# A change to a kernel

A Trainium2 kernel in raw Bass. Each change is traced through the code before it is run; then its result is given, and at the end why.

## The inputs

The reference program's inputs, by name, type and shape:

~~~text
x: float32 [6250, 128]
src: int32 [200000]
dst: int32 [200000]
L0_gnn_kernel: float32 [256, 128]
L0_gnn_bias: float32 [128]
L1_gnn_Wq: float32 [128, 128]
L1_gnn_bq: float32 [128]
L1_gnn_Wk: float32 [128, 128]
L1_gnn_bk: float32 [128]
L1_gnn_Wv: float32 [128, 128]
L1_gnn_bv: float32 [128]
L1_gnn_gamma: float32 [128]
L1_gnn_beta: float32 [128]
~~~

## The kernel

This version passes the check below. Parts that the changes do not touch are left out, as marked.

~~~python
from contextlib import ExitStack
import numpy as np
import concourse.bass as bass
from concourse import mybir
P = 128
FP32 = mybir.dt.float32
BF16 = mybir.dt.bfloat16
FP16 = mybir.dt.float16
I32 = mybir.dt.int32
ALU = mybir.AluOpType
ACT = mybir.ActivationFunctionType
AX = mybir.AxisListType
N_NODES = 6250
N_EDGES = 200000
D = 128
HEADS = 8
HEAD_DIM = D // HEADS
W = D + HEADS
# ... lines 19 to 26 left out
CHUNKS = -(-COLS // T)
# ... lines 28 to 37 left out
G = 3
# ... lines 39 to 47 left out
GSEMS = 18
# ... lines 49 to 54 left out
TILES = (N_EDGES + BINS * (P - 1)) // P
# ... lines 56 to 59 left out
GROUPS = -(-TILES // G)
TT = 13
SLOT_TILES = TT * P
assert GROUPS * G <= SLOT_TILES and slot_tiles(0) + 1 <= P
assert SLOT_TILES - N_EDGES // P <= P
REGS = 24
RING1 = 12
LANES = 2
LAG1 = 4
NT = 4
NODE_STEPS = -(-BINS // NT)
class Count:
    def __init__(self, sem):
        self.sem, self.n = sem, 0
    def inc(self, ins, by=1):
        ins.then_inc(self.sem, by)
        self.n += by
        return self.n
def build(nc, x, src, dst, k0, b0, wq, bq, wk, bk, wv, bv, gamma, beta, out):
# ... lines 79 to 82 left out
    def sem(name):
        return nc.semaphore(name).__enter__()
    def after(v, c, n=None):
        v.wait_ge(c.sem, c.n if n is None else n)
# ... lines 87 to 96 left out
    bank = [nc.psum_tensor(f"bank{i}", [P, 512], FP32).__enter__() for i in range(8)]
    ident = sb("ident", [P, P], FP32)
# ... lines 99 to 101 left out
    stats = sb("stats", [P, BINS, 6], FP32)
# ... lines 103 to 108 left out
    acc = sb("acc", [P, BINS, W], FP32)
# ... lines 110 to 119 left out
    earlier = sbp(sorting, "earlier", [P, P], FP16)
# ... lines 121 to 156 left out
    with ExitStack() as phase:
# ... lines 158 to 267 left out
        s_g = [sem(f"s_g{i}") for i in range(GSEMS)]
# ... lines 269 to 281 left out
        step0 = [sum(len(pieces(tiles_of(i), PB)) for i in range(k)) for k in range(CHUNKS + 1)]
        bins_of = pieces(BINS, RB)
        share = lambda i, n: bins_of[i * RANK_GROUPS // n:(i + 1) * RANK_GROUPS // n] if i < n else []
        group0 = [sum(groups0(i) for i in range(k)) for k in range(CHUNKS + 1)]
        tile0 = [sum(slot_tiles(i) for i in range(k)) for k in range(CHUNKS + 1)]
        added = [sum(cuts0(i) for i in range(k)) + g * G for k in range(CHUNKS) for g in range(groups0(k))]
        lots_of = lambda k: pieces(slot_tiles(k), GLOT)
        lot0 = [sum(len(lots_of(i)) for i in range(k)) for k in range(CHUNKS + 1)]
        lot_size = [b - a for k in range(CHUNKS) for a, b in lots_of(k)]
        arrived = lambda n: 16 * sum(lot_size[n % GSEMS:n + 1:GSEMS])
# ... lines 292 to 300 left out
        first_ranks = [(4 + i, bins_of[a:b]) for i, (a, b) in enumerate(pieces(RANK_GROUPS, 3))]
        beside = list(range(4 + len(first_ranks), 8 + len(first_ranks)))
        NEXT = beside[-1] + 1
        assert NEXT + step0[1] >= PAIRS + 5
# ... lines 305 to 308 left out
        with nc.Block() as block:
# ... lines 310 to 389 left out
            def _(g):
# ... lines 391 to 394 left out
                c_pool.inc(g.memset(ident[:, :], 0.0))
                c_pool.inc(g.memset(ones_b[:, :], 1.0))
                after(g, c_pool)
                c_pool.inc(g.affine_select(out=ident[:, :], in_=ident[:, :], compare_op=ALU.not_equal,
# ... lines 399 to 402 left out
                c_pool.inc(g.memset(acc[:, :, D:W0], 1.0))
# ... lines 404 to 408 left out
                assert c_pool.n == CONSTS
# ... lines 410 to 432 left out
                assert c_pool.n == WITH_B0
# ... lines 434 to 452 left out
                c.inc(g.tensor_copy(identb[:, :], ident[:, :]))
# ... lines 454 to 475 left out
                for k in range(CHUNKS):
                    g.wait_ge(s_dst, k + 1)
                    for m, (a, b) in enumerate(lots_of(k)):
# ... lines 479 to 482 left out
                        for t in range(a, b):
                            g.indirect_dma_start(out=got[:, (tile0[k] + t) % RING0, :], out_offset=None, in_=hk_d,
                                                 in_offset=bass.IndirectOffsetOnAxis(dst0[:, k % 2, t:t + 1], 0))\
                             .then_inc(s_g[(lot0[k] + m) % GSEMS], 16)
# ... lines 487 to 490 left out
                for i, (a, b) in enumerate(quads):
# ... lines 492 to 497 left out
            def _(v):
# ... lines 499 to 507 left out
                def payloads(a, b):
                    c.inc(v.tensor_scalar(out=tmp_i[:, a:b], in0=dst_e[:, a:b], scalar1=10, scalar2=None,
                                          op0=ALU.arith_shift_right))
                    c.inc(v.tensor_scalar(out=src_i[:, a:b], in0=src_i[:, a:b], scalar1=8.0, scalar2=8.0,
                                          op0=ALU.mult, op1=ALU.add))
# ... lines 513 to 515 left out
                    c.inc(v.tensor_tensor(out=halves[:, a:b, 1], in0=src_i[:, a:b], in1=tmp_i[:, a:b], op=ALU.add))
# ... lines 517 to 544 left out
                def bases(k):
# ... lines 546 to 550 left out
                    v.tensor_scalar(out=base_i[:, 0:m], in0=bank[2][0:BINS, 0:m], scalar1=lbs[:, k:k + 1],
                                    scalar2=None, op0=ALU.add).then_inc(s_pread, 1)
# ... lines 553 to 571 left out
                def digits(k, beside=()):
# ... lines 573 to 581 left out
                    c.inc(v.tensor_scalar(out=pos_i[:, 0:m], in0=pos[:, 0:m], scalar1=float(-BIG), scalar2=None,
                                          op0=ALU.add))
# ... lines 584 to 609 left out
                def values(q):
                    k, a, b = steps[q]
                    if a % OB == 0:
                        payloads_by_block(q)
                    if q >= 2:
                        v.wait_ge(s_plc, q - 1)
                    v.tensor_tensor(out=oh_t[:, q % 2, 0:b - a, :],
                                    in0=lanes_at.unsqueeze(1).to_broadcast([P, b - a, P]),
                                    in1=dig[:, 0, a:b].unsqueeze(2).to_broadcast([P, b - a, P]),
                                    op=ALU.is_equal).then_inc(s_val, 1)
                    shape = [P, BLK, JS, b - a]
                    v.tensor_tensor(
                        out=val[:, q % 2, :, :, 0:b - a],
                        in0=by_block[:, :, a % OB:a % OB + b - a].unsqueeze(2).to_broadcast(shape),
                        in1=oh_j[:, :, a:b].unsqueeze(1).to_broadcast(shape), op=ALU.mult).then_inc(s_val, 1)
                def slots(k):
                    v.wait_ge(s_low, k + 1)
                    after(v, c)
                    v.scalar_tensor_tensor(out=vv[:, :], in0=bank[4][:, P:2 * P], scalar=1024.0, in1=low[:, :],
                                           op0=ALU.mult, op1=ALU.add).then_inc(s_v, 1)
# ... lines 630 to 634 left out
                def incidences(k):
                    after(v, c)
                    c.inc(v.tensor_scalar(out=te_i[:, :], in0=lb[:, k, 1:BINS], scalar1=float(P - 1), scalar2=None,
                                          op0=ALU.add))
# ... lines 639 to 647 left out
                    c.inc(v.tensor_scalar(out=te[:, :], in0=te_i[:, :], scalar1=-1.0, scalar2=0.0,
                                          op0=ALU.add, op1=ALU.max))
# ... lines 650 to 665 left out
                    c.inc(v.tensor_reduce(out=cuts[:, :], in_=cmp[:, :, :], axis=AX.X, op=ALU.add))
                    after(v, c)
                    c.inc(v.tensor_scalar(out=lohi[:, :], in0=cuts[:, :], scalar1=tcol[:, 0:1], scalar2=None,
                                          op0=ALU.add))
# ... lines 670 to 676 left out
                def runs(k):
# ... lines 678 to 687 left out
                    v.tensor_tensor(out=run_row[:, k % 2, 1, :], in0=cum[0:1, :], in1=bin_at[0:1, :], op=ALU.add)\
                     .then_inc(s_runs, 1)
                    v.wait_ge(s_runs, k + 1)
                    c.inc(v.tensor_tensor(out=cum[:, :], in0=cum[:, :], in1=nb[:, :], op=ALU.add))
                def rows_of_slots(k):
                    v.wait_ge(s_vTs, k + 1)
                    v.wait_ge(s_bins, k + 1)
                    c.inc(v.tensor_scalar(out=binT[:, :, :].rearrange("p w j -> p (w j)"), in0=bank[2][:, 384:384 + P],
                                          scalar1=tcol_less[:, 0:1], scalar2=256.0, op0=ALU.add, op1=ALU.mult))
# ... lines 697 to 703 left out
                def cut_rows(k):
# ... lines 705 to 707 left out
                    c.inc(v.tensor_scalar(out=slot_f[:, :], in0=bank[2][0:1, 192:192 + INC],
                                          scalar1=float(tile0[k] % RING0), scalar2=None, op0=ALU.add))
# ... lines 710 to 715 left out
                def add(k, g):
# ... lines 717 to 725 left out
                    for i in range(members(k, g)):
                        if u or i:
                            v.wait_ge(s_a0, added[u] + i)
                        o = acc[:, bass.ds(regs[0][(i0 + i) % REGS], 1), 0:W0].rearrange("p a b -> p (a b)")
                        v.tensor_tensor(out=o, in0=o, in1=total0(u)[:, i * W0:(i + 1) * W0], op=ALU.add)\
                         .then_inc(s_a0, 1)
                def split_rest(u):
# ... lines 733 to 736 left out
                    v.scalar_tensor_tensor(out=rest[:, u % 4, 0:m, :], in0=acc[:, 2 * u:2 * u + m, 0:D], scalar=0.5,
# ... lines 738 to 742 left out
                def bin_tables():
                    v.wait_ge(s_rank, RANK_GROUPS * CHUNKS)
                    after(v, c)
                    v.tensor_tensor(out=end_row[:, :], in0=cum[0:1, :], in1=bin_at[0:1, :], op=ALU.add)\
                     .then_inc(s_ends, 1)
                    c.inc(v.tensor_scalar(out=tl_i[:, :], in0=cum[:, :], scalar1=float(P - 1), scalar2=None,
                                          op0=ALU.add))
# ... lines 750 to 756 left out
                    c.inc(v.tensor_tensor_scan(out=tend[:, :], data0=ones_t[:, :], data1=tl[:, :], initial=0.0,
                                               op0=ALU.mult, op1=ALU.add))
                    c.inc(v.tensor_scalar(out=step_b[:, :], in0=tl[:, :], scalar1=-1.0, scalar2=float(CAPT),
                                          op0=ALU.mult, op1=ALU.add))
# ... lines 761 to 765 left out
                    c.inc(v.tensor_reduce(out=bt_f[:, :], in_=reach[:, :, 0:BINS - 1], axis=AX.X, op=ALU.add))
# ... lines 767 to 771 left out
                    c.inc(v.tensor_reduce(out=moved[:, :], in_=reach[:, :, :], axis=AX.X, op=ALU.add))
                    after(v, c)
                    v.tensor_tensor(out=nat_row[:, :], in0=moved[:, :], in1=tile_id[:, :], op=ALU.add)\
                     .then_inc(s_nrow, 1)
                def normalise(i):
                    n0, n1 = x_lots[i]
                    v.wait_ge(s_x[i], 32 if n1 == BINS else 16)
                    for n in range(n0, n1):
                        c.inc(v.bn_stats(out=stats[:, n, :], in_=xs0[:, n, :]))
                    after(v, c)
                    for n in range(n0, n1):
                        c.inc(v.bn_aggr(out=mv[:, n, :], in_=stats[:, n, :]))
                    after(v, c)
                    v.tensor_scalar(out=rstd[:, n0:n1], in0=mv[:, n0:n1, 1], scalar1=1e-5, scalar2=None, op0=ALU.add)\
                     .then_inc(s_var0, 1)
                def scale(i):
                    n0, n1 = x_lots[i]
                    v.wait_ge(s_root0, i + 1)
                    c.inc(v.reciprocal(out=rstd[:, n0:n1], in_=rstd[:, n0:n1]))
                    after(v, c)
                    v.scalar_tensor_tensor(out=nbias[:, n0:n1], in0=mv[:, n0:n1, 0], scalar=-1.0, in1=rstd[:, n0:n1],
                                           op0=ALU.mult, op1=ALU.mult).then_inc(s_ln0, 1)
# ... lines 794 to 804 left out
                scale(0)
# ... lines 806 to 808 left out
                scale(1)
                pair(3)
                normalise(2)
                scale(2)
# ... lines 813 to 820 left out
                values(0)
                for i in range(step0[1]):
                    if i + 1 < step0[1]:
                        values(i + 1)
# ... lines 825 to 841 left out
                values(step0[1])
                groups = [(i, g) for i in range(CHUNKS) for g in range(groups0(i))]
                for k in range(1, CHUNKS + 1):
                    n = len(pieces(tiles_of(k), PB)) if k < CHUNKS else 0
                    for g in range(turn_groups(k)):
                        if g < groups0(k - 1) and group0[k - 1] + g >= LAG0:
                            add(*groups[group0[k - 1] + g - LAG0])
                        for i in step_at(g, n):
                            if i and k + 1 < CHUNKS:
                                ranks(k + 1, share(i - 1, n - 1))
                            if i < n - 1:
                                values(step0[k] + i + 1)
                            elif k + 1 < CHUNKS:
                                digits(k + 1)
                                values(step0[k] + i + 1)
# ... lines 857 to 874 left out
                for k, g in groups[-LAG0:]:
                    add(k, g)
            @block.tensor
            def _(t):
# ... lines 879 to 932 left out
                def turn(k):
                    t.wait_ge(s_v, k + 1)
                    t.wait_ge(s_pread, min(k + 3, CHUNKS) if k else 1)
                    t.transpose(bank[2][:, 256:256 + P], vv[:, :], ident[:, :]).then_inc(s_vt, 1)
                def cut(k):
                    t.wait_ge(s_inc, k + 1)
                    t.matmul(bank[2][:, 0:INC], binT[:, :, :].rearrange("p w j -> p (w j)"), pick[:, :],
                             start=True, stop=False)
                    t.matmul(bank[2][:, 0:INC], rT[:, :], pick[:, :], start=False, stop=True)
                    t.matmul(bank[2][0:1, 192:192 + INC], tcol_b[:, :], pick[:, :], start=True, stop=True)\
                     .then_inc(s_x0, 1)
                regs = {}
                def sums(k, g):
# ... lines 946 to 962 left out
                    if m < len(lots_of(k)):
                        n = lot0[k] + m
                        t.wait_ge(s_g[n % GSEMS], arrived(n))
# ... lines 966 to 975 left out
                def pair(u):
                    if u < PAIRS:
# ... lines 978 to 980 left out
                        for i in range(len(nodes(u))):
                            ins = t.transpose(bank[5 + u % 2 * 2][:, i * P:(i + 1) * P], hn[:, u % 2, i, :], ident[:, :])
# ... lines 983 to 994 left out
                for i in range(3):
                    ins = t.transpose(bank[7][:, i * P:(i + 1) * P], wn[:, i, :], ident[:, :])
# ... lines 997 to 1015 left out
                cut(0)
# ... lines 1017 to 1023 left out
                for k in range(1, CHUNKS + 1):
                    n = len(pieces(tiles_of(k), PB)) if k < CHUNKS else 0
                    for g in range(turn_groups(k)):
# ... lines 1027 to 1042 left out
                        if n and g == stage_at(n, 2):
                            cut(k)
            @block.scalar
            def _(a):
                def counts_down(k):
# ... lines 1048 to 1050 left out
                    a.activation(cnt_b[0:m, :], bank[2][0:m, 0:BINS], ACT.Copy).then_inc(s_cntb, 1)
                def low_half(k):
                    a.wait_ge(s_plc, step0[k + 1])
                    a.wait_ge(s_v, k)
                    a.activation(low[:, :], bank[4][:, 0:P], ACT.Copy).then_inc(s_low, 1)
                def keep(k):
# ... lines 1057 to 1059 left out
                    a.activation(vT[:, k, :].rearrange("p (j w) -> p w j", w=BLK),
                                 bank[2][:, 256:256 + P].rearrange("p (w j) -> p w j", j=JS), ACT.Copy).then_inc(s_vTs, 1)
                def hot(k, g):
# ... lines 1063 to 1067 left out
                    for i in range(members(k, g)):
                        n = g * G + i
                        ins = a.activation(away[:, u % 2, i, :], iota1[:, :], ACT.Abs, scale=1.0,
# ... lines 1071 to 1075 left out
                    a.activation(oh0[:, u % OHR, :, :], away[:, u % 2, :, :], ACT.Relu, scale=-1.0, bias=1.0)\
                     .then_inc(s_oh0, 1)
                def pair(u):
                    if u < PAIRS:
                        if u >= 2:
                            a.wait_ge(s_tr0, u - 1)
                        for i, n in enumerate(nodes(u)):
                            ins = a.activation(hn[:, u % 2, i, :], xs0[:, n, :], ACT.Relu, scale=rstd[:, n:n + 1],
                                               bias=nbias[:, n:n + 1])
                        ins.then_inc(s_hn, 1)
                    if 0 <= u - 1 < PAIRS:
# ... lines 1087 to 1091 left out
                        a.activation(hT[:, w % 2, 0:m, :],
                                     bank[5 + w % 2 * 2][:, 0:m * P].rearrange("p (a b) -> p a b", b=P),
                                     ACT.Copy).then_inc(s_hT0, 1)
                    if 0 <= u - 2 < PAIRS:
# ... lines 1096 to 1102 left out
                        a.activation(own_s[:, w % OWN, 0:m, :], own, ACT.Copy).then_inc(s_oc, 1)
                        if 2 * w % LOT == 0 and 2 * w >= 2 * LOT:
                            a.wait_ge(s_hkw, 16 * (2 * w // LOT - 1))
                        a.activation(acc[:, 2 * w:2 * w + m, 0:D], hk, ACT.Copy, scale=2.0)
                        a.activation(hk3[:, 2 * w % (2 * LOT):2 * w % (2 * LOT) + m, 0:D], hk, ACT.Copy)\
                         .then_inc(s_hi, 1)
                    if 0 <= u - 4 < PAIRS:
# ... lines 1110 to 1112 left out
                        a.activation(hk3[:, 2 * w % (2 * LOT):2 * w % (2 * LOT) + m, D:2 * D],
                                     rest[:, w % 4, 0:m, :], ACT.Copy).then_inc(s_mid, 1)
# ... lines 1115 to 1118 left out
                a.dma_start(k0_s[:, :, :], k0.rearrange("(t p) f -> p t f", p=P)).then_inc(s_wl, 16)
                a.dma_start(b0_b[:, :], b0.rearrange("(a n) -> a n", a=1).to_broadcast([P, D])).then_inc(s_wl, 16)
                for i, w in enumerate((wq, wk, wv)):
# ... lines 1122 to 1134 left out
                a.activation(wT[:, :, :], bank[7][:, 0:3 * P].rearrange("p (a b) -> p a b", b=P), ACT.Copy)\
# ... lines 1136 to 1167 left out
    hs = sb("hs", [P, BINS, D], FP32)
# ... lines 1169 to 1176 left out
    nt = lambda k: min(NT, BINS - k * NT)
    cut = lambda k: slice(k * NT, k * NT + nt(k))
    with ExitStack() as phase:
        rc = sbp(phase, "rc", [P, BINS], FP32)
        upd = sbp(phase, "upd", [P, 2, NT, D], FP32)
        eps = sbp(phase, "eps", [P, 1], FP32)
        none = sbp(phase, "none", [P, NT], FP32)
        hT1 = sbp(phase, "hT1", [P, 2, NT * P], FP32)
        new_kv = sbp(phase, "new_kv", [P, 4, NT, 2 * D], FP32)
# ... lines 1186 to 1195 left out
        x_pieces = [(0, 1), (1, 3), (3, 6), (6, 9), (9, NODE_STEPS)]
# ... lines 1197 to 1213 left out
        with nc.Block() as block:
            @block.vector
            def _(v):
                c = Count(sem("s_v4"))
                def update(k):
                    m = nt(k)
                    for i, (p, q) in enumerate(x_pieces):
                        if k == p:
                            v.wait_ge(s_x2[i], 32 if q < NODE_STEPS else 48)
                    for i in range(m):
                        n = k * NT + i
                        ins = v.scalar_tensor_tensor(out=upd[:, k % 2, i, :], in0=acc[:, n, 0:D],
                                                     scalar=rc[:, n:n + 1], in1=hs[:, n, :],
                                                     op0=ALU.mult, op1=ALU.add)
                    ins.then_inc(s_x1, 1)
                    v.wait_ge(s_x1, k + 1)
                    c.inc(v.scalar_tensor_tensor(out=xs[:, cut(k), :], in0=upd[:, k % 2, 0:m, :], scalar=0.0,
                                                 in1=xs[:, cut(k), :], op0=ALU.max, op1=ALU.add))
                    after(v, c)
                    for n in range(k * NT, k * NT + m):
                        c.inc(v.bn_stats(out=stats[:, n, :], in_=xs[:, n, :]))
                    after(v, c)
                    for n in range(k * NT, k * NT + m):
                        ins = v.bn_aggr(out=mv[:, n, :], in_=stats[:, n, :])
                    ins.then_inc(s_var1, 1)
                def scale(k):
                    v.wait_ge(s_root1, k + 1)
                    c.inc(v.reciprocal(out=rstd[:, cut(k)], in_=rstd[:, cut(k)]))
                    c.inc(v.tensor_tensor(out=nbias[:, cut(k)], in0=none[:, 0:nt(k)], in1=mv[:, cut(k), 0],
                                          op=ALU.subtract))
                    after(v, c)
                    v.tensor_tensor(out=nbias[:, cut(k)], in0=nbias[:, cut(k)], in1=rstd[:, cut(k)], op=ALU.mult)\
                     .then_inc(s_ln1, 1)
# ... lines 1247 to 1265 left out
                c.inc(v.reciprocal(out=rc[:, :], in_=acc[:, :, D]))
                after(v, c)
                for i, (a, b) in enumerate(quads):
# ... lines 1269 to 1275 left out
                for k in range(NODE_STEPS + 1):
                    for lag, stage in ((0, update), (1, scale)):
                        if 0 <= k - lag < NODE_STEPS:
# ... lines 1279 to 1281 left out
            def _(g):
                c = Count(sem("s_gmid"))
                def clear(k):
                    g.wait_ge(s_x1, k + 1)
                    c.inc(g.memset(acc[:, cut(k), 0:D], 0.0))
                    c.inc(g.memset(acc[:, cut(k), D:W], 1e-8))
# ... lines 1288 to 1313 left out
                def plus_beta(k):
                    g.wait_ge(s_h1, k + 1)
                    c.inc(g.tensor_tensor(out=xs[:, cut(k), :], in0=xs[:, cut(k), :],
                                          in1=bet[:, :].unsqueeze(1).to_broadcast([P, nt(k), D]), op=ALU.add))
                bias_rows()
                for k in range(NODE_STEPS + 3):
                    for lag, stage in ((0, clear), (3, plus_beta)):
                        if 0 <= k - lag < NODE_STEPS:
# ... lines 1322 to 1324 left out
            def _(t):
                def turn(k):
# ... lines 1327 to 1329 left out
                    for i in range(nt(k)):
                        ins = t.transpose(bank[k % 2][:, i * P:(i + 1) * P], hs[:, k * NT + i, :], ident[:, :])
                    ins.then_inc(s_t1, 1)
                def project(k):
                    t.wait_ge(s_e1, k + 1)
                    for i in range(nt(k)):
                        n = k * NT + i
# ... lines 1337 to 1340 left out
                        t.matmul(bank[2 + n % 6][:, 0:3 * D], hT1[:, k % 2, i * P:(i + 1) * P],
                                 wT[:, :, :].rearrange("p a b -> p (a b)"), start=True, stop=False)
                        t.matmul(bank[2 + n % 6][:, 0:3 * D], pick_b[:, :], b_rows[:, :, :].rearrange("p a b -> p (a b)"),
                                 start=False, stop=True).then_inc(s_mm1, 1)
                for i, (a, b) in enumerate(quads):
                    t.wait_ge(s_nat[i], 16 * (b - a))
                    for j in range(a, b):
                        ins = t.transpose(bank[2 + i][:, (j - a) * P:(j - a + 1) * P], nat[:, j, :], ident[:, :])
                    ins.then_inc(s_natT, 1)
                for k in range(NODE_STEPS + 1):
                    if k < NODE_STEPS:
                        turn(k)
                    if k:
                        project(k - 1)
            @block.scalar
            def _(a):
                def root(k):
                    a.wait_ge(s_var1, k + 1)
                    a.activation(rstd[:, cut(k)], mv[:, cut(k), 1], ACT.Sqrt, bias=eps[:, 0:1]).then_inc(s_root1, 1)
                def normal(k):
                    a.wait_ge(s_ln1, k + 1)
                    for n in range(k * NT, k * NT + nt(k)):
                        ins = a.activation(hs[:, n, :], xs[:, n, :], ACT.Relu, scale=rstd[:, n:n + 1],
                                           bias=nbias[:, n:n + 1])
                    ins.then_inc(s_h1, 1)
                def copy_h(k):
                    m = nt(k) * P
                    a.wait_ge(s_t1, k + 1)
                    if k >= 2:
                        a.wait_ge(s_mm1, (k - 1) * NT)
                    a.activation(hT1[:, k % 2, 0:m], bank[k % 2][:, 0:m], ACT.Copy).then_inc(s_e1, 1)
                def take(k):
                    if k >= 4:
                        a.wait_ge(s_kvw[k % 4], 16 * (k // 4))
                    for i in range(nt(k)):
                        n = k * NT + i
                        a.wait_ge(s_mm1, n + 1)
                        a.activation(new_kv[:, k % 4, i, :], bank[2 + n % 6][:, D:3 * D], ACT.Copy)
                        a.activation(qs[:, n, :], bank[2 + n % 6][:, 0:D], ACT.Copy).then_inc(s_qkv, 1)
                for k in range(NODE_STEPS + 3):
                    for lag, stage in ((0, root), (1, normal), (3, take), (1, copy_h)):
                        if 0 <= k - lag < NODE_STEPS:
                            stage(k - lag)
            @block.sync
            def _(sp):
                head = (BINS - 1) * P
                whole = x[0:head, :].rearrange("(n p) f -> p n f", p=P)
                for i, (p, q) in enumerate(x_pieces):
                    n0, n1 = p * NT, min(q * NT, BINS - 1)
                    sp.dma_start(xs[:, n0:n1, :], whole[:, n0:n1, :]).then_inc(s_x2[i], 16)
                    n1 = min(q * NT, BINS)
                    sp.dma_start(hs[:, n0:n1, :], own_view[:, n0:n1, :]).then_inc(s_x2[i], 16)
                    if i == 0:
                        for t, b in ((bqkv[:, 0, :], bq), (bqkv[:, 1, :], bk), (bqkv[:, 2, :], bv),
                                     (gam[:, :], gamma), (bet[:, :], beta)):
                            sp.dma_start(t, b.rearrange("(a n) -> a n", a=1).to_broadcast([P, D]))\
                              .then_inc(s_wl2, 16)
                sp.wait_ge(s_lane, 1)
                sp.dma_start(lane_d.rearrange("(c p s) -> p c s", p=P, s=P), lane_n[:, :, :]).then_inc(s_bin, 16)
                sp.wait_ge(s_xpad2, 1)
                sp.dma_start(xs[0:LAST_NODES, BINS - 1, :], x[head:N_NODES, :]).then_inc(s_x2[-1], 16)
                sp.dma_start(bin_row[:, :], bin_d.rearrange("(a n) -> a n", a=1)).then_inc(s_bin, 16)
                kv_view = kv_d.rearrange("(n p) f -> p n f", p=P)
                for k in range(NODE_STEPS):
                    sp.wait_ge(s_qkv, k * NT + nt(k))
                    sp.dma_start(kv_view[:, cut(k), :], new_kv[:, k % 4, 0:nt(k), :])\
                      .then_inc(s_kvw[k % 4], 16)
                sp.wait_ge(s_bin, 32)
                for i in range(4):
                    sp.wait_ge(s_kvw[i], 16 * len(range(i, NODE_STEPS, 4)))
    by_head = lambda t: t.rearrange("p n (h d) -> p n h d", d=HEAD_DIM)
    with ExitStack() as phase:
        kv = sbp(phase, "kv", [P, RING1, G, 2 * D], FP32)
        oh_f = sbp(phase, "oh_f", [P, 8, G, P], FP32)
        ohT = sbp(phase, "ohT", [P, 4, G * P], FP32)
        lane_r = sbp(phase, "lane_r", [P, LANES, 2, G * P], BF16)
        off = sbp(phase, "off", [P, 2, G * P], BF16)
        s_lr = [sem(f"s_lr{i}") for i in range(LANES)]
        s_off = sem("s_off")
        prod = sbp(phase, "prod", [P, 2, G, D], FP32)
# ... lines 1421 to 1427 stand in the diff
        s_prod = sem("s_prod")
        s_att = sem("s_att")
        s_exp = sem("s_exp")
        s_wgh = sem("s_wgh")
        s_s = sem("s_s")
        s_a1 = sem("s_a1")
        FEW = -(-(N_EDGES // P) // G) - 2
        assert FEW % 3 == 0
        queries_at = lambda u: 1 + (u % 3 if u < FEW else (u - FEW) % 2)
        totals_at = lambda u: (0, 4, 5)[u % 3] if u < FEW else (0, 4)[(u - FEW) % 2]
        one_before = lambda u: u - 3 if u < FEW + 2 else u - 2
        total = lambda u: bank[totals_at(u)]
# ... lines 1440 to 1457 stand in the diff
        s_root2 = sem("s_root2")
        s_fin = sem("s_fin")
        s_out = sem("s_out")
        weight = bank[6][:, 0:G * HEADS].rearrange("p (g h) -> p g h", h=HEADS)
        with nc.Block() as block:
            @block.sync
            def _(sp):
                for w in range(-(-GROUPS // 2)):
                    if w >= LANES:
                        sp.wait_ge(s_off, 2 * (w - LANES + 1))
                    lanes = lane_d[2 * w * G * P:2 * (w + 1) * G * P].rearrange("(a n) -> a n", a=1)
                    sp.dma_start(lane_r[:, w % LANES, :, :].rearrange("p a b -> p (a b)"),
                                 lanes.to_broadcast([P, 2 * G * P])).then_inc(s_lr[w % LANES], 16)
                body = out[0:(BINS - 1) * P, :].rearrange("(n p) f -> p n f", p=P)
                for k in range(NODE_STEPS):
                    sp.wait_ge(s_fin, 2 * (k + 1))
                    if k < NODE_STEPS - 1:
                        sp.dma_start(body[:, cut(k), :], acc[:, cut(k), 0:D]).then_inc(s_out, 16)
                sp.dma_start(out[(BINS - 1) * P:N_NODES, :], acc[0:LAST_NODES, BINS - 1, 0:D]).then_inc(s_out, 16)
                sp.wait_ge(s_out, 16 * NODE_STEPS)
            @block.gpsimd
            def _(g):
                for u in range(GROUPS):
                    r = u % RING1
                    if u >= RING1:
                        g.wait_ge(s_wgh, u - RING1 + 1)
                    for i in range(G):
# ... lines 1485 to 1491 stand in the diff
                                    in1=gam[:, :].unsqueeze(1).to_broadcast([P, nt(k), D]), op=ALU.mult)\
                     .then_inc(s_fin, 1)
                    g.wait_ge(s_fin, 2 * k + 1)
                    g.tensor_tensor(out=acc[:, cut(k), 0:D], in0=acc[:, cut(k), 0:D], in1=xs[:, cut(k), :],
                                    op=ALU.add).then_inc(s_fin, 1)
            @block.vector
            def _(v):
                def hot(u):
                    if u >= 8:
                        v.wait_ge(s_s, u - 7)
                    shape = [P, G, P]
                    v.tensor_tensor(out=oh_f[:, u % 8, :, :],
                                    in0=bank[7][:, 0:P].unsqueeze(1).to_broadcast(shape),
                                    in1=r1[:, u * G:u * G + G].unsqueeze(2).to_broadcast(shape),
# ... lines 1506 to 1512 stand in the diff
                def reduce(u):
                    v.wait_ge(s_prod, u + 1)
                    if u >= 2:
                        v.wait_ge(s_exp, u - 1)
                    return c.inc(v.tensor_reduce(out=att[:, u % 2, :, :], in_=by_head(prod[:, u % 2, :, :]),
                                                 axis=AX.X, op=ALU.add))
                def clip(u, reduced):
                    lim = 10.0 * HEAD_DIM ** 0.5
                    after(v, c, reduced)
                    v.tensor_scalar(out=att[:, u % 2, :, :], in0=att[:, u % 2, :, :], scalar1=-lim, scalar2=lim,
                                    op0=ALU.max, op1=ALU.min).then_inc(s_att, 1)
                def weigh(u):
                    v.wait_ge(s_exp, u + 1)
                    if u >= 4:
                        v.wait_ge(s_s, u - 3)
                    v.tensor_tensor(out=by_head(wv_s[:, u % 4, :, 0:D]),
                                    in0=by_head(kv[:, u % RING1, :, D:2 * D]),
                                    in1=weight.unsqueeze(3).to_broadcast([P, G, HEADS, HEAD_DIM]),
                                    op=ALU.mult).then_inc(s_wgh, 1)
                regs = {}
                def add(u, i):
                    s = u * G + i
                    if s % REGS == 0:
                        n = min(REGS, GROUPS * G - s)
                        _, regs[0] = nc.values_load_multi_w_load_instructions(
                            bin_row[0:1, s:s + n], engines=[mybir.EngineType.DVE], min_val=0,
                            max_val=BINS - 1, skip_runtime_bounds_check_because="a count of 48 comparisons")
                    if i == 0:
                        v.wait_ge(s_s, u + 1)
                    v.wait_ge(s_a1, s)
                    o = acc[:, bass.ds(regs[0][s % REGS], 1), :].rearrange("p a b -> p (a b)")
                    v.tensor_tensor(out=o, in0=o, in1=total(u)[:, i * W:(i + 1) * W], op=ALU.add)\
                     .then_inc(s_a1, 1)
                def inverse_sums(k):
                    v.wait_ge(s_a1, complete[k])
# ... lines 1548 to 1565 stand in the diff
                    ins.then_inc(s_var2, 1)
                def scale(j):
                    v.wait_ge(s_root2, j + 1)
                    c.inc(v.reciprocal(out=inverse(j), in_=deviation(j)))
                    c.inc(v.reciprocal(out=rstd[:, in_lot(j)], in_=deviation(j)))
                    after(v, c)
                    v.scalar_tensor_tensor(out=nbias[:, in_lot(j)], in0=mv[:, in_lot(j), 0], scalar=-1.0,
# ... lines 1573 to 1611 stand in the diff
                def distance(u):
                    w = u // 2
                    a.wait_ge(s_lr[w % LANES], 16 * (w // LANES + 1))
                    a.activation(off[:, u % 2, :], lane_r[:, w % LANES, u % 2, :], ACT.Abs, scale=1.0,
                                 bias=my_lane[:, 0:1]).then_inc(s_off, 1)
                def own_lane(u):
                    a.wait_ge(s_off, u + 1)
                    if u >= 4:
                        a.wait_ge(s_q, u - 3)
                    a.activation(ohT[:, u % 4, :], off[:, u % 2, :], ACT.Relu, scale=-1.0, bias=1.0).then_inc(s_oT, 1)
                def expo(u):
                    a.wait_ge(s_att, u + 1)
                    if u >= 1:
                        a.wait_ge(s_wgh, u)
                    if u >= 4:
                        a.wait_ge(s_s, u - 3)
                    a.activation(wv_s[:, u % 4, :, D:W], att[:, u % 2, :, :], ACT.Exp,
                                 scale=float(HEAD_DIM) ** -0.5)
                    a.activation(weight, att[:, u % 2, :, :], ACT.Exp, scale=float(HEAD_DIM) ** -0.5)\
                     .then_inc(s_exp, 1)
# ... lines 1632 to 1643 stand in the diff
                    else:
                        a.wait_ge(s_a1, FEW * G)
                    a.wait_ge(s_var2, lots2[j][1])
                    a.activation(deviation(j), mv[:, in_lot(j), 1], ACT.Sqrt, bias=eps[:, 0:1]).then_inc(s_root2, 1)
                def normal(j, k):
                    a.wait_ge(s_ln2, j + 1)
                    for n in range(k * NT, k * NT + nt(k)):
# ... lines 1651 to 1675 stand in the diff
                def queries(u):
                    s = u * G
                    if s % REGS == 0:
                        n = min(REGS, GROUPS * G - s)
                        _, regs[0] = nc.values_load_multi_w_load_instructions(
                            bin_row[0:1, s:s + n], engines=[mybir.EngineType.PE], min_val=0,
                            max_val=BINS - 1, skip_runtime_bounds_check_because="a count of 48 comparisons")
                    rows = [qs[:, bass.ds(regs[0][(s + i) % REGS], 1), :].rearrange("p a b -> p (a b)") for i in range(G)]
                    for row in rows:
                        t.lower_ap(row)
                    t.wait_ge(s_oT, u + 1)
                    if u >= 3:
                        t.wait_ge(s_prod, one_before(u) + 1)
                    for i in range(G):
                        ins = t.matmul(bank[queries_at(u)][:, i * D:(i + 1) * D], ohT[:, u % 4, i * P:(i + 1) * P], rows[i],
                                       start=True, stop=True)
                    ins.then_inc(s_q, 1)
                def sums(u):
                    t.wait_ge(s_wgh, u + 1)
                    t.wait_ge(s_o1, u + 1)
                    if u >= 3:
                        t.wait_ge(s_a1, (one_before(u) + 1) * G)
                    for i in range(G):
                        ins = t.matmul(total(u)[:, i * W:(i + 1) * W], oh_f[:, u % 8, i, :],
                                       wv_s[:, u % 4, i, :], start=True, stop=True)
# ... lines 1701 to 1713 stand in the diff
    import concourse.bacc as bacc
    from concourse.bass_utils import run_bass_kernel_spmd
    nc = bacc.Bacc("TRN2", target_bir_lowering=False, num_devices=1)
    arrays, args = {}, []
    for name in _INS:
        a = np.ascontiguousarray(inputs[name])
        arrays[f"in_{name}"] = a
        args.append(nc.dram_tensor(f"in_{name}", a.shape, mybir.dt.from_np(a.dtype), kind="ExternalInput").ap())
    out = nc.dram_tensor("out", (N_NODES, D), FP32, kind="ExternalOutput").ap()
    build(nc, *args, out)
    r = run_bass_kernel_spmd(nc, [arrays], core_ids=[0])
    return r.results[0]["out"]
~~~

## The check

Each version is built for the chip and then run in the instruction-level simulator with its race detector on. The run must end, and the outputs must be finite and agree with the reference within bounds. A version can fail by a data race, a semaphore race, a deadlock, NaN or inf, wrong values, a read of memory that it has not written, or a refusal by the build. The simulator fills memory that was never written with NaN and refuses most reads of bytes that still belong to an earlier tile. The race detector takes semaphore waits and drains, with what follows from them, as order. Queue order serves between TensorE's matmuls and transposes, except in the row-tile case below; on another engine it does not order a compute instruction's write after an earlier compute instruction's read, whatever the distance. It also counts as data races, when nothing orders them, two engines on one PSUM bank and 32-partition quadrant, reads included; two matmuls from different row tiles of one tiling mode into one bank and quadrant; and two Pool instructions in which different Q7 cores both read or both write the same 16 partitions, the cores being counted from each operand's start partition. A wait on an engine's compute instruction covers its earlier compute instructions. Most reads of SBUF or PSUM bytes last written under another tensor's name are refused, padding included.

## Change 1, to the kernel above

~~~diff
--- before.py
+++ after.py
@@ -1421,7 +1421,7 @@
         att = sbp(phase, "att", [P, 2, G, HEADS], FP32)
         wv_s = sbp(phase, "wv_s", [P, 4, G, W], FP32)
         s_i1 = sem("s_i1")
-        s_gk = [sem(f"s_gk{i}") for i in range(RING1)]
+        before_1 = [16 * sum(lot_size[i::GSEMS]) for i in range(RING1)]
         s_o1 = sem("s_o1")
         s_oT = sem("s_oT")
         s_q = sem("s_q")
@@ -1440,18 +1440,19 @@
         complete = [(N_EDGES + min((k + 1) * NT, BINS) * (P - 1)) // P for k in range(NODE_STEPS)]
         end_at = [(complete[k] - 1) // G + LAG1 for k in range(NODE_STEPS)]
         assert end_at[0] - LAG1 > FEW + 1 and complete[-1] == TILES
-        lots2 = [(0, 3), (3, 6), (6, 9), (9, 11), (11, 12), (12, 13)]
+        lots2 = [(0, 3), (3, 6), (6, 9), (9, 11), (11, 13)]
         assert lots2[-1][1] == NODE_STEPS
         in_lot = lambda j: slice(lots2[j][0] * NT, min(lots2[j][1] * NT, BINS))
         eps = sbp(phase, "eps2", [P, 1], FP32)
         rw = lambda k: bank[7][:, P + k % 2 * NT * HEADS:P + (k % 2 * NT + nt(k)) * HEADS]\
             .rearrange("p (n h) -> p n h", h=HEADS)
-        own_rows = lambda k: bank[3][:, 0:nt(k) * D].rearrange("p (n f) -> p n f", f=D)
+        with_own = lambda k: bank[3][:, 0:nt(k) * D].rearrange("p (n f) -> p n f", f=D)
         deviation = lambda j: bank[5][:, in_lot(j)]
         inverse = lambda j: bank[5][:, P + in_lot(j).start:P + in_lot(j).stop]
         s_own = sem("s_own2")
         c = Count(sem("s_v5"))
-        summed = {}
+        averaged = {}
+        s_kept = sem("s_kept2")
         s_ln2 = sem("s_ln2")
         s_z = sem("s_z")
         s_var2 = sem("s_var2")
@@ -1485,7 +1486,7 @@
                         t = u * G + i
                         g.indirect_dma_start(out=kv[:, r, i, :], out_offset=None, in_=kv_d,
                                              in_offset=bass.IndirectOffsetOnAxis(dst_i[:, t:t + 1], 0))\
-                         .then_inc(s_gk[r], 16)
+                         .then_inc(s_g[r], 16)
                 for k in range(NODE_STEPS):
                     g.wait_ge(s_z, k + 1)
                     g.tensor_tensor(out=acc[:, cut(k), 0:D], in0=acc[:, cut(k), 0:D],
@@ -1506,7 +1507,7 @@
                                     op=ALU.is_equal).then_inc(s_o1, 1)
                 def product(u):
                     v.wait_ge(s_q, u + 1)
-                    v.wait_ge(s_gk[u % RING1], 16 * G * (u // RING1 + 1))
+                    v.wait_ge(s_g[u % RING1], before_1[u % RING1] + 16 * G * (u // RING1 + 1))
                     v.tensor_tensor(out=prod[:, u % 2, :, :],
                                     in0=bank[queries_at(u)][:, 0:G * D].rearrange("p (g f) -> p g f", f=D),
                                     in1=kv[:, u % RING1, :, 0:D], op=ALU.mult).then_inc(s_prod, 1)
@@ -1548,18 +1549,13 @@
                     c.inc(v.reciprocal(out=rw(k), in_=acc[:, cut(k), D:W]))
                 def mean(k):
                     after(v, c)
-                    c.inc(v.tensor_tensor(
+                    averaged[k] = c.inc(v.tensor_tensor(
                         out=by_head(acc[:, cut(k), 0:D]), in0=by_head(acc[:, cut(k), 0:D]),
                         in1=rw(k).unsqueeze(3).to_broadcast([P, nt(k), HEADS, HEAD_DIM]), op=ALU.mult))
-                def with_own(k):
-                    after(v, c)
+                def statistics(k):
                     v.wait_ge(s_own, k + 1)
-                    summed[k] = c.inc(v.tensor_tensor(out=acc[:, cut(k), 0:D], in0=acc[:, cut(k), 0:D],
-                                                      in1=own_rows(k), op=ALU.add))
-                def statistics(k):
-                    after(v, c)
-                    for n in range(k * NT, k * NT + nt(k)):
-                        c.inc(v.bn_stats(out=stats[:, n, :], in_=acc[:, n, 0:D]))
+                    for n in range(nt(k)):
+                        c.inc(v.bn_stats(out=stats[:, k * NT + n, :], in_=with_own(k)[:, n, :]))
                     after(v, c)
                     for n in range(k * NT, k * NT + nt(k)):
                         ins = v.bn_aggr(out=mv[:, n, :], in_=stats[:, n, :])
@@ -1573,39 +1569,37 @@
                                            in1=inverse(j), op0=ALU.mult, op1=ALU.mult).then_inc(s_ln2, 1)
                 def end_pieces(u):
                     for j, (k0, k1) in enumerate(lots2):
-                        if end_at[k1 - 1] + 1 == u and end_at[k1 - 1] < end_at[-1]:
+                        if end_at[k1 - 1] + 2 == u:
                             scale(j)
+                    for k in range(NODE_STEPS):
+                        if end_at[k] + 1 == u:
+                            statistics(k)
                     for k in range(NODE_STEPS):
                         if end_at[k] == u:
                             inverse_sums(k)
                             mean(k)
-                            if k == NODE_STEPS - 1:
-                                scale(len(lots2) - 2)
-                            with_own(k)
-                            statistics(k)
                 v.memset(eps[:, :], 1e-6)
                 v.wait_ge(s_i1, 1)
                 for u in range(5):
                     hot(u)
-                for u in range(GROUPS + LAG1):
+                for u in range(GROUPS + LAG1 + 2):
                     if u < GROUPS:
                         product(u)
-                    if u >= LAG1:
+                    if LAG1 <= u < GROUPS + LAG1:
                         add(u - LAG1, 0)
                     if u < GROUPS:
                         reduced = reduce(u)
-                    if u >= LAG1:
+                    if LAG1 <= u < GROUPS + LAG1:
                         add(u - LAG1, 1)
                     if u < GROUPS:
                         clip(u, reduced)
-                    if u >= LAG1:
+                    if LAG1 <= u < GROUPS + LAG1:
                         add(u - LAG1, 2)
                     if 1 <= u <= GROUPS:
                         weigh(u - 1)
                     if u + 5 < GROUPS:
                         hot(u + 5)
                     end_pieces(u)
-                scale(len(lots2) - 1)
             @block.scalar
             def _(a):
                 a.activation(bank[7][:, 0:P], iota1[:, :], ACT.Copy).then_inc(s_i1, 1)
@@ -1632,12 +1626,9 @@
                 for u in range(4):
                     distance(u)
                     own_lane(u)
-                def copy_own(k):
-                    if k:
-                        after(a, c, summed[k - 1])
-                    else:
-                        a.wait_ge(s_prod, FEW)
-                    a.activation(own_rows(k), hs[:, cut(k), :], ACT.Copy).then_inc(s_own, 1)
+                def keep_sum(k):
+                    a.wait_ge(s_own, k + 1)
+                    a.activation(acc[:, cut(k), 0:D], with_own(k), ACT.Copy).then_inc(s_kept, 1)
                 def root(j):
                     if j:
                         a.wait_ge(s_ln2, j)
@@ -1651,25 +1642,24 @@
                         ins = a.activation(acc[:, n, 0:D], acc[:, n, 0:D], ACT.Identity, scale=rstd[:, n:n + 1],
                                            bias=nbias[:, n:n + 1])
                     ins.then_inc(s_z, 1)
-                copies = {k: max(end_at[k] - 1, end_at[k - 1] if k else 0) for k in range(NODE_STEPS)}
-                roots = {j: end_at[k1 - 1] for j, (k0, k1) in enumerate(lots2)}
+                roots = {j: end_at[k1 - 1] + 1 for j, (k0, k1) in enumerate(lots2)}
                 normals = {k: (j, roots[j] + 2 + k - k0) for j, (k0, k1) in enumerate(lots2) for k in range(k0, k1)}
-                for u in range(GROUPS + LAG1 + 4):
+                for u in range(GROUPS + LAG1 + 5):
                     if u + 4 < GROUPS:
                         distance(u + 4)
                         own_lane(u + 4)
                     if u < GROUPS:
                         expo(u)
                     for k in range(NODE_STEPS):
-                        if copies[k] == u:
-                            copy_own(k)
+                        if end_at[k] + 1 == u:
+                            keep_sum(k)
                     for j in range(len(lots2)):
                         if roots[j] == u:
                             root(j)
                     for k, (j, when) in normals.items():
                         if when == u:
                             normal(j, k)
-                assert max(when for j, when in normals.values()) < GROUPS + LAG1 + 4
+                assert max(when for j, when in normals.values()) < GROUPS + LAG1 + 5
             @block.tensor
             def _(t):
                 regs = {}
@@ -1701,13 +1691,27 @@
                     ins.then_inc(s_s, 1)
                 for u in range(3):
                     queries(u)
-                for u in range(GROUPS + 2):
+                def add_own(k):
+                    after(t, c, averaged[k])
+                    if k:
+                        t.wait_ge(s_var2, k)
+                        t.wait_ge(s_kept, k)
+                    else:
+                        t.wait_ge(s_prod, FEW)
+                    o = bank[3][:, 0:nt(k) * D]
+                    t.matmul(o, ident[:, :], acc[:, cut(k), 0:D], start=True, stop=False)
+                    t.matmul(o, ident[:, :], hs[:, cut(k), :].rearrange("p n f -> p (n f)"), start=False, stop=True)\
+                     .then_inc(s_own, 1)
+                for u in range(GROUPS + LAG1):
                     if u + 3 < FEW:
                         queries(u + 3)
-                    if u >= 2:
+                    if 2 <= u < GROUPS + 2:
                         sums(u - 2)
                     if FEW <= u + 3 < GROUPS:
                         queries(u + 3)
+                    for k in range(NODE_STEPS):
+                        if end_at[k] == u:
+                            add_own(k)
 _INS = ['x', 'src', 'dst', 'L0_gnn_kernel', 'L0_gnn_bias', 'L1_gnn_Wq', 'L1_gnn_bq', 'L1_gnn_Wk',
         'L1_gnn_bk', 'L1_gnn_Wv', 'L1_gnn_bv', 'L1_gnn_gamma', 'L1_gnn_beta']
 def kernel(**inputs):
~~~

### Trace

1. Hunks in order:
- `s_gk` (12 semaphores) goes. `before_1 = [16 * sum(lot_size[i::GSEMS]) ...]` gives offsets for reusing `s_g[0..11]`.
- `lots2` ends in (11, 13) instead of (11, 12), (12, 13). `own_rows` becomes `with_own`, still bank 3, columns 0:nt*128. `summed` becomes `averaged`, and `s_kept` is new.
- The gather increments `s_g[r]`, and `product` waits on `before_1 + 16*G*(u//12+1)`.
- `mean` records `averaged[k]`. The vector add of own rows goes, and `statistics` reads bank 3.
- `end_pieces` is rescheduled (mean at end_at, statistics at +1, scale at +2), and the vector loop grows by 2.
- Scalar: `copy_own` becomes `keep_sum`, which reads bank 3 and writes `acc`. Roots move by +1 and the loop by +1.
- Tensor: `add_own` runs two fp32 matmuls into bank 3, and the loop runs to GROUPS + LAG1.

2. Constants. BINS = 49, so NODE_STEPS = 13 and nt(12) = 1. TILES = (200000 + 49*127)//128 = 1611, GROUPS = 537, FEW = 521 - 2 = 519. `complete` is 1566, 1570, 1574, 1578, 1582, 1586, 1590, 1594, 1598, 1602, 1606, 1610, 1611. `end_at` is 525, 527, 528, 529, 531, 532, 533, 535, 536, 537, 539, 540, 540.

3. Gather semaphores. Can a leftover of layer 0 satisfy a layer 1 wait? In layer 0, `s_g[(lot0[k] + m) % GSEMS]` receives 16 per tile, so semaphore i ends at 16*sum(lot_size[i::18]), exactly `before_1[i]`. Layer 0's `sums` waits `arrived(n)` for its lots, whose last value per semaphore is that total. Layer 1 adds 48 per group: u = 0 waits before+48, u = 12 waits before+96. The refill at u = 12 waits `s_wgh` >= 1, and `weigh(0)` follows `product(0)`. No two fills of one slot are in flight. The printed lines show nothing that clears or exits `s_g`. Closed.

4. Last lot and loop ends. Vector: u = 540 runs statistics(10), then mean(11), mean(12). u = 541 runs scale(3), statistics(11), statistics(12). u = 542 runs scale(4), and `range(543)` includes it. Scalar: roots[4] = 541, normals for 11 and 12 at 543 and 544, below 546. Tensor: u = 540 is the last of range(541) and runs add_own(11) and add_own(12). Everything runs once.

5. Does it deadlock at the tail? add_own(12) waits `s_var2` >= 12 and `s_kept` >= 12. Those come from statistics(11) at vector turn 541 and keep_sum(11) at scalar turn 541. Both need add_own(11), which needs averaged[11] from vector turn 540. Mean(12), ahead of statistics(11) on the vector queue, needs no tensor work beyond the sums. Middle trip k = 1: the tensor at 527 waits for statistics(0) at vector 526 and keep_sum(0) at scalar 526. The latter follows expo(526), which needs queries(526), issued at tensor turn 523. root(4) waits `s_ln2` >= 4, from scale(3), which waits for root(3) at scalar 540. No cycle.

6. Is `averaged[k]` known when the tensor block is traced? The vector block stands before it, so the dictionary is filled. Only vector instructions increment `c`, and the wait covers mean(k).

7. Is bank 3 free at add_own(0)? Queries use banks 1 to 3 for u < 519, the last in bank 3 being u = 518. `t.wait_ge(s_prod, FEW)` waits until product(518) has read it. Afterwards queries use 1 and 2, totals 0 and 4. Closed for the first write. For k >= 1 the write waits on both readers through `s_var2` and `s_kept`.

8. NaN through the identity. The matmul contracts over partitions, so a NaN in padding lanes 106..127 of bin 48 would spread to all lanes. `clear` sets `acc` to 0 and 1e-8 on all partitions, and the one-hot sums add finite values. The reciprocal is at most about 1e8, times 0 is 0. `hs` covers all 128 partitions, and its projection already enters `queries` by contraction over lanes. Finite, no spread.

9. Operands of add_own. `ident` is fp32 [128,128], the moving side is 4*128 = 512 fp32, and the output is one 2 KiB bank. One side is left as [P, 4, 128] because rows of `acc` have stride W; how the builder compares it with a 2-D output is not shown. `start=True` then `start=False` over the same region is a plain accumulation group. By the Trainium skill's PSUM page, VectorE and ScalarE may both read fp32 from PSUM.

10. `rw(k)` reuse in bank 7. mean(k+1) begins with `after(v, c)`, which covers mean(k)'s read before inverse_sums(k+2) writes that half. Closed for 10/11/12 too.

11. Who reads bank 3 after add_own(k)? Vector: `v.wait_ge(s_own, k + 1)` then `v.bn_stats(..., in_=with_own(k)[:, n, :])`. Scalar: `a.wait_ge(s_own, k + 1)` then `a.activation(acc[:, cut(k), 0:D], with_own(k), ACT.Copy)`. Both are released by the same increment. Does anything order the two reads? `statistics` does not wait on `s_kept`; `keep_sum` does not wait on `s_var2`.

12. Indirect orders, k = 0. Vector at u = 526 has last waited for `s_exp` >= 526 in weigh(525), that is expo(525), which precedes keep_sum(0) on the scalar queue. Scalar at 526 has waited through expo(526) for `s_att` >= 527, that is clip(526), which precedes statistics(0) on the vector queue. The tensor waits for both only before add_own(1). So bn_stats of bins 0..3 and the ScalarE copy of bank 3 are unordered, over all four quadrants.

13. The Trainium skill's PSUM page says that any two different engines on one bank and quadrant at once raise `PSUM_COLLISION`, ScalarE-read with VectorE-read included, and that the readers mostly get wrong data. The check counts it as a data race, reads included. The replaced code had a scalar write and a vector read of bank 3, ordered by `s_own` and by `summed`. The new pair has no such order, and it recurs for every k.

14. Weighing. The gather counts, the schedule, bank 3's hand-over from the queries and the padding lanes all close. The 3-D moving operand is a small build risk. The simultaneous reads of bank 3 by VectorE and ScalarE follow from the printed waits on every schedule, first at k = 0. The forecast is a data race in the form of a PSUM bank conflict.

Verdict before the run: it fails with a data race (chance of passing: 4 in 100).

### Result

The version failed with a data race.

~~~text
PsumBankConflict: PSUM bank conflict (core 0): Activation READ(bank3) and the earlier DVE READ(bank3) both use PSUM bank 3, partitions 0-31, and nothing orders them: the earlier instruction is DVE instruction #8265 and engine Activation is only synchronized with DVE instructions through #8260.
Prior Instruction I-131134 : DVE BNStats out=[dt.float32@stats_set+18:[[294, 128], [1, 6]]] in=[dt.float32@bank3_set+384:[[512, 128], [1, 128]]]  update:S[s_v5]++1
Current Instruction I-137141 : ACT Activation wait:S[s_own2]>=1 out=[dt.float32@acc_set:[[6664, 128], [136, 4], [1, 128]]] in=[dt.float32@bank3_set:[[512, 128], [1, 512]], 0, 1, 0] func=ActivationFunctionType.Copy  update:S[s_kept2]++1
~~~

## Trying a fix

Steps 11 to 13 found it. The earlier DVE instruction #8265 is `bn_stats` of bin 3, at `bank3_set+384`; the `ACT.Copy` of `keep_sum(0)` waits only for `s_own2` at 1 and is synchronized through #8260. The two readers need an order, supplied through `s_var2`.

~~~diff
--- before.py
+++ after.py
@@ -1629,4 +1629,5 @@
                 def keep_sum(k):
                     a.wait_ge(s_own, k + 1)
+                    a.wait_ge(s_var2, k + 1)
                     a.activation(acc[:, cut(k), 0:D], with_own(k), ACT.Copy).then_inc(s_kept, 1)
                 def root(j):
~~~

`s_var2` at k + 1 covers every `bn_stats` of `statistics(k)`, so the ScalarE read follows. Both run at turn `end_at[k] + 1`; there the vector needs `expo` only of the turn before, and `scale` a root of an earlier scalar turn, so no cycle appears, also at 541 with bins lots 11 and 12. The remaining risk is a hidden second fault in the tail, such as a race on `acc` or a value error. Chance of passing: 88 in 100.

The patched version passed the check.

The run confirms that `s_var2` orders the two reads of bank 3 without a deadlock; it was not run on a chip. The patch cures the fault. ScalarE now waits for `bn_aggr` too, which the order of the two reads does not need, and `t.wait_ge(s_var2, k)` in `add_own` is now implied by `s_kept`. The forecast's "bins lots 11 and 12" should read node steps 11 and 12, both in the lot (11, 13).

## Why change 1 failed

Two engines on one PSUM bank and quadrant need an order between them, reads included; this comes from the message and from the Trainium skill's PSUM page. Before the change ScalarE wrote bank 3 and VectorE read it, ordered by `s_own` one way and by `summed` the other.

A chip could be harmed too: by that page, overlapping ScalarE and VectorE reads raise `PSUM_COLLISION` and mostly return wrong data. Whether they overlap in a given chip run was not tried.

The trace in hindsight. The forecast before the first run was right, and steps 11 to 13 decided it. Step 14 is false where it says "The simultaneous reads of bank 3 by VectorE and ScalarE follow from the printed waits on every schedule": the waits leave the reads unordered on every schedule; they allow an overlap and do not force one. Step 12's bound is correct but not the tightest: `expo(526)` also waits `s_wgh` >= 526, so ScalarE has seen `weigh(525)`, after `clip(526)`. The recounted 1566, 525, 519, 537 and the loop ends hold. Step 9 left open how the builder takes the 3-D moving operand; the failing version was built and ran to this point, and the patched version keeps that operand. It also keeps the reused `s_g` counts of step 3.

To carry over. When a change gives one PSUM bank and quadrant a second reader on another engine, look for an order between the two readers, by a direct wait or through other waits; a shared wait on the producer orders neither against the other.
